# A change to a kernel

A Trainium2 kernel in raw Bass. Each change is traced through the code before it is run; then its result is given, and at the end why.

## The inputs

From the reference program:

~~~python
kernel_name = 'mk_hybrid_d1_jaxref_r8_fc5d6f'
~~~

The reference program's inputs, by name, type and shape:

~~~text
L0_attn_a_x: float32 [1, 2048, 128]
L0_attn_a_adaptive_scale: float32 [16]
L0_attn_a_Wq: float32 [1024, 128]
L0_attn_a_bq: float32 [1024]
L0_attn_a_Wk: float32 [1024, 128]
L0_attn_a_bk: float32 [1024]
L0_attn_a_Wv: float32 [1024, 128]
L0_attn_a_bv: float32 [1024]
L0_attn_a_Wo: float32 [128, 1024]
L0_attn_a_bo: float32 [128]
L0_attn_a_gamma: float32 [128]
L0_attn_a_beta: float32 [128]
L0_attn_b_w_aq: float32 [128, 8, 128]
L0_attn_b_w_ak: float32 [128, 8, 128]
L0_attn_b_w_av: float32 [128, 8, 128]
L0_attn_b_w_ao: float32 [8, 128, 128]
L0_ffn_W1: float32 [128, 512]
L0_ffn_b1: float32 [512]
L0_ffn_W2: float32 [512, 128]
L0_ffn_b2: float32 [128]
~~~

## The kernel

This version passes the check below. Parts that the changes do not touch are left out, as marked.

~~~python
from contextlib import ExitStack
import numpy as np
import concourse.bass as bass
from concourse import mybir
F32 = mybir.dt.float32
F32R = mybir.dt.float32r
F16 = mybir.dt.float16
I32 = mybir.dt.int32
ALU = mybir.AluOpType
ACT = mybir.ActivationFunctionType
X_AXIS = mybir.AxisListType.X
P = 128
T = 2048
D = 128
TILES = T // P
BLK = 512
BLOCKS = T // BLK
BT = BLK // P
EPS = 1e-5
HA, DA = 16, 64
SCALE_A = DA ** -0.5
ITER_A = HA // 2
UNITS_A = 2 * BLOCKS
STEPS_A = TILES // 2
G_A = UNITS_A * STEPS_A
SLOTS_A = 4
# ... lines 27 to 30 left out
WV_AT = 2 * DA + 1
BV_AT = WV_AT + DA
WCOL = BV_AT + DA
V1_AT = 2
V2_AT = V1_AT + DA
VCOL = V2_AT + DA
HB, DB = 8, 128
VB = DB + 1
ITER_B = HB // 2
UNITS_B = 2 * BLOCKS
MASKED = -1e30
INTER = 512
CH = INTER // P
# ... lines 44 to 49 stand in the diff
G_B = 2 * sum(steps_b(q) for q in range(BLOCKS))
def ring_items_a(ul, step, first, last):
    hs, qb = divmod(ul, BLOCKS)
    ahead, at = (1, 2 * step + 4) if step < 6 else (2, 2 * step - 12)
    items = []
    if step == 6 and not (last and ul + 1 == UNITS_A):
        items += [("rows", 1)]
    if not (last and ul + ahead >= UNITS_A):
        items += [("max", ahead, at), ("max", ahead, at + 1)]
# ... lines 59 to 71 left out
    hs, qb = divmod(ul, BLOCKS)
# ... lines 73 to 92 left out
    hs, qb = divmod(ul, BLOCKS)
# ... lines 94 to 101 left out
ROWS_LEAD = BLOCKS + 2 + 16
# ... lines 103 to 118 left out
def build(nc, x, adaptive_scale, Wq, bq, Wk, bk, Wv, bv, Wo, bo, gamma, beta,
          w_aq, w_ak, w_av, w_ao, W1, b1, W2, b2, rope_cos, rope_sin, out):
    ctx = ExitStack()
    with ctx:
        def sb(name, shape, dt=F32):
            return ctx.enter_context(nc.sbuf_tensor(name, shape, dt))
        def pb(name, shape):
            return ctx.enter_context(nc.psum_tensor(name, shape, F32))
        def sem(name):
            return ctx.enter_context(nc.semaphore(name))
        X = sb("X", [P, TILES, D])
        XN = sb("XN", [P, TILES, D])
        XNT = sb("XNT", [P, T])
        VP = sb("VP", [P, 2, TILES, VCOL], F16)
        PAB = sb("PAB", [P, 2 * TILES * VB])
        RAW = sb("RAW", [P, 4 * HA * DA])
# ... lines 135 to 143 stand in the diff
        W1s = sb("W1s", [P, INTER])
        W2s = sb("W2s", [P, CH, D])
        ident = sb("ident", [P, P])
        rowmask = sb("rowmask", [AUX, BT, P])
        bo_b = sb("bo_b", [P, D])
# ... lines 149 to 158 left out
        negmax = sb("negmax", [P, BT])
        negparts = sb("negparts", [P, AUX])
        rden = sb("rden", [P, BT])
        ones_f = sb("ones_f", [P, P])
        vsum = sb("vsum", [P, 1])
        vbound = sb("vbound", [P, 1])
# ... lines 165 to 170 stand in the diff
        QL = [sb(f"QL{i}", [P, T], F32R) for i in range(2)]
        ident_r = sb("ident_r", [P, P], F32R)
        later_keys = sb("later_keys", [P, P], F32R)
        later_keys_t = sb("later_keys_t", [P, P], F32R)
        ones_r = sb("ones_r", [AUX, P], F32R)
        MROW = sb("MROW", [AUX, 2, BLK], F32R)
        wqk_raw = RAW[:, 0:HA * P].rearrange("p (h c) -> p h c", c=P)
        wv_raw = RAW[:, HA * P:HA * P + HA * DA].rearrange("p (j c) -> p j c", c=P)
        wo_raw = RAW[:, HA * P + HA * DA:HA * P + 2 * HA * DA].rearrange("p (j c) -> p j c", c=P)
        braw = F[0:HA, 1, 0:P]
        sraw = F[:, 1, P:P + HA]
        WQK = SHARED[:, 0:HA * WCOL].rearrange("p (h c) -> p h c", c=WCOL)
        WoT = SHARED[:, HA * WCOL:HA * WCOL + 8 * D].rearrange("p (j c) -> p j c", c=D)
        A2 = SHARED[:, HA * WCOL + 8 * D:HA * WCOL + 8 * D + T].rearrange("p (t c) -> p t c", c=D)
        COS = SHARED[:, 0:T]
        SIN = SHARED[:, T:2 * T]
        WAO = SHARED[:, 2 * T:2 * T + HB * D].rearrange("p (h c) -> p h c", c=D)
        WQKB = RAW[:, 0:HB * 2 * DB].rearrange("p (h a c) -> p h a c", a=2, c=DB)
        WVB = RAW[:, HB * 2 * DB:HB * 3 * DB].rearrange("p (h c) -> p h c", c=DB)
        half_ab = SLOTS_A * BLK
        PA = PAB[:, 0:half_ab].bitcast(F16).rearrange("p (s q) -> p s q", s=SLOTS_A)
        PB = PAB[:, half_ab:2 * half_ab].bitcast(F16).rearrange("p (s q) -> p s q", s=SLOTS_A)
        VBS = PAB[:, :].rearrange("p (a t c) -> p a t c", a=2, c=VB)
        PRB = PR[:, 0, :].rearrange("p (s q) -> p s q", s=2)
        MB = VF
        SWAP = PR[:, 1, :].rearrange("p (s q) -> p s q", s=2)
        HID = [VP[:, :, :, :].rearrange("p a t c -> p (a t c)")[:, 0:2 * CH * BLK].bitcast(F32),
               PAB[:, 0:CH * BLK]]
        HID = [h.rearrange("p (j q) -> p j q", j=CH) for h in HID]
        mask_raw = F[:, 0, 0:2 * P].rearrange("p (a c) -> p a c", a=2)
        ST = [pb(f"ST{i}", [P, 2 * BLK]) for i in range(2)]
        RING = [pb(f"RING{i}", [P, BLK]) for i in range(2)]
        OO = pb("OO", [P, 2 * BLK])
        O = [OO[:, 0:BLK], OO[:, BLK:2 * BLK]]
        RING3 = [RING[0], RING[1], O[1]]
        QUARTER = [ST[i // 2][:, (i % 2) * BLK:(i % 2 + 1) * BLK] for i in range(4)]
        SB = [QUARTER[0], QUARTER[1]]
        OB = [(O[0], QUARTER[2]), (O[1], QUARTER[3])]
        x_in = [sem(f"x_in{b}") for b in range(BLOCKS)]
        w_in = sem("w_in")
# ... lines 211 to 214 left out
        const_r = sem("const_r")
# ... lines 216 to 219 left out
        rstd_ready = sem("rstd_ready")
        y_applied = sem("y_applied")
        y_ready = sem("y_ready")
        xn_ready = sem("xn_ready")
        xnt_put = sem("xnt_put")
# ... lines 225 to 230 stand in the diff
        wt_act = sem("wt_act")
        wt_dve = sem("wt_dve")
        ones_set = sem("ones_set")
        parts_moved = [sem(f"parts_moved{i}") for i in range(2)]
# ... lines 235 to 247 left out
        def phase(n):
# ... lines 249 to 255 left out
            s.max_ready = sem(f"max_ready_{n}")
# ... lines 257 to 259 left out
            s.exps = sem(f"exps_{n}")
# ... lines 261 to 263 left out
        sa, sbb = phase("a"), phase("b")
# ... lines 265 to 267 left out
        block = ctx.enter_context(nc.Block())
        @block.sync
        def _(sp):
            xin = x[0].rearrange("(t p) c -> p t c", p=P)
            for b in range(BLOCKS):
                sp.dma_start(X[:, b * BT:(b + 1) * BT, :], xin[:, b * BT:(b + 1) * BT, :]).then_inc(x_in[b], 16)
            sp.dma_start(wqk_raw[0:DA, :, :], Wq.rearrange("(h d) c -> d h c", d=DA)).then_inc(w_in, 16)
            sp.dma_start(wqk_raw[DA:P, :, :], Wk.rearrange("(h d) c -> d h c", d=DA)).then_inc(w_in, 16)
            sp.dma_start(braw[:, 0:DA], bq.rearrange("(h d) -> h d", d=DA)).then_inc(w_in, 16)
            sp.dma_start(braw[:, DA:P], bk.rearrange("(h d) -> h d", d=DA)).then_inc(w_in, 16)
            sp.dma_start(sraw, adaptive_scale.partition_broadcast(P)).then_inc(w_in, 16)
            sp.dma_start(wv_raw, Wv.rearrange("(j p) c -> p j c", p=P)).then_inc(vw_in, 16)
            sp.dma_start(wo_raw, Wo.rearrange("p (j c) -> p j c", c=P)).then_inc(vw_in, 16)
            sp.dma_start(WQK[:, :, BV_AT:WCOL], bv.rearrange("(h d) -> h d", d=DA).partition_broadcast(P)
                         ).then_inc(vw_in, 16)
            for dst, src in ((bo_b, bo), (gamma_b, gamma), (beta_b, beta), (b2_b, b2)):
                sp.dma_start(dst[:, :], src.partition_broadcast(P)).then_inc(c_in, 16)
            sp.dma_start(b1c[:, :], b1.rearrange("(j p) -> p j", p=P), allow_slow_non_contiguous=True
                         ).then_inc(fw_in, 16)
            sp.dma_start(W1s[:, :], W1).then_inc(fw_in, 16)
            sp.dma_start(W2s[:, :, :], W2.rearrange("(j p) n -> p j n", p=P)).then_inc(fw_in, 16)
            wait(sp, wt_put, 8)
            sp.dma_start(WQKB[:, :, 0, :], w_aq).then_inc(bweights, 16)
            sp.dma_start(WQKB[:, :, 1, :], w_ak).then_inc(bweights, 16)
            sp.dma_start(WVB, w_av).then_inc(bweights, 16)
            def move_parts(hs, blk, item, scores_before):
# ... lines 294 to 304 stand in the diff
                head = g // STEPS_A // BLOCKS
                for n, item in ITEMS_A[g]:
                    if item[0] == "project":
                        move_parts((head + 1) % 2, item[1], n, head * BLOCKS * STEPS_A)
            wait(sp, sa.ring_taken, END_A)
            sp.dma_start(COS, rope_cos).then_inc(bweights, 16)
            sp.dma_start(SIN, rope_sin).then_inc(bweights, 16)
            sp.dma_start(WAO, w_ao.rearrange("h d m -> d h m")).then_inc(bweights, 16)
            oout = out[0].rearrange("(t p) c -> p t c", p=P)
            for b in range(BLOCKS):
                wait(sp, x_ready, BLOCKS + b + 1)
                sp.dma_start(oout[:, b * BT:(b + 1) * BT, :], X[:, b * BT:(b + 1) * BT, :]).then_inc(out_done, 16)
            wait(sp, out_done, 16 * BLOCKS)
        @block.gpsimd
        def _(pool):
            tick = [0]
            def link(ins):
                tick[0] += 1
                ins.then_inc(pchain, 1)
                pool.wait_ge(pchain, tick[0])
            link(pool.memset(ident[:, :], 0.0))
            pool.affine_select(out=ident[:, :], in_=ident[:, :], compare_op=ALU.not_equal, fill=1.0, base=0,
                               pattern=[[-1, P]], channel_multiplier=1).then_inc(consts, 1)
            link(pool.memset(mask_raw, 0.0))
# ... lines 329 to 332 left out
            link(pool.memset(rowmask[:, :, :], 0.0))
            for half in range(2):
                ins = pool.affine_select(out=rowmask[:, :, :], in_=rowmask[:, :, :], compare_op=ALU.not_equal,
                                         fill=1.0, base=-half * BT, pattern=[[-1, BT], [0, P]],
                                         channel_multiplier=1)
                if half == 0:
# ... lines 339 to 350 stand in the diff
                vp = VP[:, hs, half * 8:half * 8 + 8, :]
                vf = VF[:, half, :].rearrange("p (t c) -> p t c", c=DA)
                pool.wait_ge(v_high, index + 1)
                pool.tensor_tensor(vp[:, :, V2_AT:VCOL], vf, vp[:, :, V1_AT:V2_AT], ALU.subtract
                                   ).then_inc(v_ready, 1)
            def p_low(step, g):
                pool.wait_ge(sa.exps, g + 1)
                wait(pool, sa.pv, g - SLOTS_A + 1)
                s = step % SLOTS_A
                pool.tensor_tensor(PB[:, s, :], PR[:, step % 2, :], PA[:, s, :], ALU.subtract
                                   ).then_inc(p_low_ready, 1)
            for half in range(2):
                values_rest(0, half, half)
            pool.wait_ge(c_in, 64)
            pool.wait_ge(xnt_put, BLOCKS)
            pool.tensor_tensor(XN[:, :, :], XN[:, :, :], bo_b[:, :].unsqueeze(1).broadcast_to((P, TILES, D)),
                               ALU.add).then_inc(xbo, 1)
            pool.tensor_tensor(X[:, :, :], X[:, :, :], beta_b[:, :].unsqueeze(1).broadcast_to((P, TILES, D)),
                               ALU.add).then_inc(xbo, 1)
            for g in range(ITER_A * G_A):
                u, step = divmod(g, STEPS_A)
                head = u // BLOCKS
                if step == 0 and u % BLOCKS == 0 and head + 1 < HA:
                    pool.tensor_copy(WST[:, (head + 1) % 2, 0:WCOL], WQK[:, head + 1, :]).then_inc(sa.wst_ready, 1)
                for n, item in values_before(g, 2):
                    values_rest((head + 1) % 2, item[1], (head + 1) * 2 + item[1])
                p_low(step, g)
            for b in range(BLOCKS):
                pool.wait_ge(y_applied, b + 1)
                y = XN[:, b * BT:(b + 1) * BT, :]
                pool.tensor_tensor(y, y, gamma_b[:, :].unsqueeze(1).broadcast_to((P, BT, D)), ALU.mult
                                   ).then_inc(y_ready, 1)
            pool.wait_ge(bweights, 16 * 6)
            def stage_b(par, head):
                pool.tensor_copy(WST[:, par, 0:2 * DB], WQKB[:, bass.ds(head, 1), :, :].rearrange(
                    "p z a c -> p (z a c)"))
                pool.tensor_copy(WST[:, par, 2 * DB:3 * DB], WVB[:, bass.ds(head, 1), :].rearrange(
                    "p z c -> p (z c)")).then_inc(sbb.wst_ready, 1)
            stage_b(0, 0)
            def rope_sum_b(j, item):
                pool.wait_ge(sbb.ring_taken, item + 1)
                s = j % 2
                pool.tensor_tensor(F[:, s, :], F[:, s, :], SWAP[:, s, :], ALU.add).then_inc(sbb.rope_summed, 1)
            def low_b(hs, j, index):
                q = slice(j // 2 * BLK, (j // 2 + 1) * BLK)
                high, low = ((QH, QL), (KH, KL))[j % 2]
                pool.wait_ge(sbb.high_ready, index + 1)
                pool.tensor_tensor(low[hs][:, q], F[:, j % 2, :], high[hs][:, q].bitcast(F32),
# ... lines 399 to 406 left out
            def heads_b(it, first=False, last=False):
                k = SKIP if first else 0
                for ul in range(UNITS_B):
                    hs, qb = divmod(ul, BLOCKS)
                    head = it * 2 + hs + 1
                    if qb == 0 and not (last and hs == 1):
                        stage_b(1 - hs, head)
                    for step in range(steps_b(qb)):
                        for item in ring_items_b(ul, step, first, last):
                            if item[0] == "project":
                                rope_sum_b(item[1], LEAD_B - SKIP + it * RING_B + k)
                                low_b(1 - hs, item[1], head * 2 * BLOCKS + item[1])
# ... lines 419 to 424 left out
        def _(act):
            def deviations(n):
                act.wait_ge(var_ready, n + 1)
                slot = n % SLOTS_LN
                act.activation(std[:, slot, :], meanvar[:, slot, :, 1], ACT.Sqrt, bias=eps[:, :]
                               ).then_inc(std_ready, 1)
            def transposed_block(n, bank):
                act.wait_ge(xnt_put, n + 1)
                b = n % BLOCKS
                act.activation(XNT[:, b * BLK:(b + 1) * BLK], bank, ACT.Copy).then_inc(xnt_ready, 1)
# ... lines 435 to 440 stand in the diff
            act.activation(PR[:, 1, :].rearrange("p (h c) -> p h c", c=DA), WQK[:, :, BV_AT:WCOL], ACT.Square,
                           scale=0.125).then_inc(squared, 1)
            for i in range(4, 8):
                act.wait_ge(wt_put, i + 1)
                if i == 4:
                    act.wait_ge(vscale_ready, 2)
                bank = QUARTER[i % 4]
                src4 = bank.rearrange("p (a c) -> p a c", c=P)
                if i < 6:
                    ins = act.activation(WQK[:, (i - 4) * 8:(i - 3) * 8, WV_AT:BV_AT],
                                         bank.rearrange("p (a c) -> p a c", c=DA), ACT.Copy, scale=vup[:, 0:1])
                else:
                    ins = act.activation(WoT[:, (i - 6) * 4:(i - 6) * 4 + 4, :], src4, ACT.Copy,
                                         scale=vdown[:, 0:1])
                ins.then_inc(wt_act, 1)
            for b in range(BLOCKS):
                transposed_block(b, O[b % 2][:, :])
            def values_first(hs, half, item):
                vp = VP[:, hs, half * 8:half * 8 + 8, :]
                vf = VF[:, half, :].rearrange("p (t c) -> p t c", c=DA)
                act.wait_ge(sa.ring_taken, item + 1)
                act.activation(vp[:, :, V1_AT:V2_AT], vf, ACT.Copy).then_inc(v_high, 1)
            for half in range(2):
                values_first(0, half, BLOCKS + half)
            for g in range(ITER_A * G_A):
# ... lines 466 to 474 stand in the diff
                for j in range(CH):
                    n = (r * BLOCKS + b) * CH + j
                    act.wait_ge(hid_put, n + 1)
                    wait(act, ffn_put, r * BLOCKS + b - 1)
                    act.activation(HID[b % 2][:, j, :], QUARTER[j], ACT.Relu, bias=b1c[:, j:j + 1]
# ... lines 480 to 496 left out
            def high_part_b(hs, j, index, scores_before):
# ... lines 498 to 500 left out
                high = (QH, KH)[j % 2]
                act.activation(high[hs][:, q], F[:, j % 2, :], ACT.Copy).then_inc(sbb.high_ready, 1)
# ... lines 503 to 514 left out
            def exps_b(it, first=False, last=False):
# ... lines 516 to 518 left out
                for ul in range(UNITS_B):
# ... lines 520 to 522 left out
                    for step in range(n):
# ... lines 524 to 526 left out
                        act.activation(PRB[:, step % 2, c0:BLK], SB[step % 2][:, c0:BLK], ACT.Exp,
                                       scale=1.0 / DB).then_inc(sbb.exps, 1)
# ... lines 529 to 533 left out
                        if step + 2 < n or spread is not None:
                            act.wait_ge(sbb.exps, g)
                        if step + 2 < n:
                            fill(step % 2, ul % 2, max(0, step + 2 - BT * qb) * P)
                        elif spread is not None:
# ... lines 539 to 560 left out
        def _(dve):
            tick = [0]
            def link(ins):
                ins.then_inc(chain, 1)
                tick[0] += 1
                dve.wait_ge(chain, tick[0])
            def statistics(n, b, src):
                for i in range(BT):
                    ins = dve.bn_stats(stats[:, i, :], src[:, b * BT + i, :])
                link(ins)
# ... lines 571 to 573 left out
            def normalise(n, b, src=X, signal=xn_ready):
# ... lines 575 to 578 left out
                for i in range(BT):
                    ins = dve.tensor_scalar(XN[:, b * BT + i, :], src[:, b * BT + i, :], meanvar[:, slot, i, 0:1],
                                            rstd[:, slot, i:i + 1], ALU.subtract, ALU.mult)
                ins.then_inc(signal, 1)
            dve.memset(eps[:, :], EPS)
            dve.memset(ones_f[:, :], 1.0)
            dve.memset(ones_r[:, :].bitcast(F32), 1.0).then_inc(const_r, 1)
# ... lines 586 to 589 left out
                    dve.wait_ge(x_in[b + 1], 16)
                    dve.wait_ge(var_ready, b + 1)
                    statistics(b + 1, b + 1, X)
                normalise(b, b)
            dve.wait_ge(consts, 3)
# ... lines 595 to 601 stand in the diff
                link(dve.tensor_scalar(vbound[:, :], RING[0][:, 0:1], 1e-30, 1e35, ALU.max, ALU.min))
                link(dve.tensor_scalar(vexp[:, :].bitcast(I32), vbound[:, :].bitcast(I32), 1, 0x7F800000,
                                       ALU.arith_shift_right, ALU.bitwise_and))
                dve.tensor_scalar(vup[:, :].bitcast(I32), vexp[:, :].bitcast(I32), -1.0, float(204 << 23),
                                  ALU.mult, ALU.add).then_inc(vscale_ready, 1)
                dve.tensor_scalar(vdown[:, :].bitcast(I32), vexp[:, :].bitcast(I32), 1.0, float(50 << 23),
# ... lines 608 to 633 stand in the diff
                wait(dve, v_ready, index - 1)
                dve.tensor_tensor(VF[:, half, :].rearrange("p (t c) -> p t c", c=DA),
                                  bank[:, :].rearrange("p (t c) -> p t c", c=DA),
                                  WST[:, hs, BV_AT:WCOL].unsqueeze(1).broadcast_to((P, 8, DA)),
                                  ALU.add).then_inc(sa.ring_taken, 1)
            def take_max(s, bank, item, qt, c, width, chunks, last):
                dve.wait_ge(s.ring_put, item + 1)
                dve.reduce_max(maxes[:, qt, c:c + 1], bank[:, 0:width], X_AXIS).then_inc(s.ring_taken, 1)
                if last:
                    dve.wait_ge(s.ring_taken, item + 1)
                    link(dve.tensor_reduce(negmax[:, :], maxes[:, :, 0:chunks], X_AXIS, ALU.max, negate=True))
# ... lines 645 to 659 stand in the diff
                rows = bank[0:count, 0:P].unsqueeze(1).broadcast_to((count, BT, P))
                dve.tensor_tensor(dst.rearrange("p (a c) -> p a c", c=P), rows, rowmask[0:count, :, :],
                                  ALU.mult).then_inc(s.ring_taken, 1)
            def take_turned(s, bank, item):
                dve.wait_ge(s.ring_put, item + 1)
                dve.tensor_copy(AT[:, :], bank[:, :]).then_inc(s.ring_taken, 1)
            def take_output(s, bank, item, acc, qb):
                dve.wait_ge(s.ring_put, item + 1)
                a = acc[:, qb * BT:(qb + 1) * BT, :]
                dve.tensor_tensor(a, a, bank[:, :].rearrange("p (a c) -> p a c", c=D),
                                  ALU.add).then_inc(s.ring_taken, 1)
            def normalise_a(ul, units_done):
# ... lines 672 to 674 left out
                link(dve.reciprocal(rden[:, :], o[:, :, 0]))
                dve.tensor_tensor(A2[:, qb * BT:(qb + 1) * BT, hs * DA:(hs + 1) * DA], o[:, :, V1_AT:V2_AT],
                                  rden[:, :].unsqueeze(2).broadcast_to((P, BT, DA)), ALU.mult
                                  ).then_inc(a2_ready, 1)
            for blk in range(BLOCKS):
                take_projected_a(0, blk, RING3[blk % 3], blk, blk // 2)
            for half in range(2):
                take_values_a(0, half, RING3[(BLOCKS + half) % 3], BLOCKS + half, half)
# ... lines 683 to 693 stand in the diff
                head, qb = divmod(u, BLOCKS)
                if step == LAG_A and u:
                    normalise_a((u - 1) % UNITS_A, u)
# ... lines 697 to 706 stand in the diff
                        take_values_a((head + 1) % 2, item[1], bank, n, (head + 1) * 2 + item[1])
                    elif item[0] == "turned":
                        take_turned(sa, bank, n)
                    else:
                        take_output(sa, bank, n, XN, (qb - 1) % BLOCKS)
            def settle(*places):
                for i in places:
                    what, b = SETTLE[i]
                    if what == "x":
                        a = X[:, b * BT:(b + 1) * BT, :]
                        dve.wait_ge(y_ready, b + 1)
                        link(dve.tensor_tensor(a, a, XN[:, b * BT:(b + 1) * BT, :], ALU.add))
# ... lines 719 to 732 left out
            take_turned(sa, RING3[(END_A - 2) % 3], END_A - 2)
            normalise_settled(4)
            take_output(sa, RING3[(END_A - 1) % 3], END_A - 1, XN, BLOCKS - 1)
# ... lines 736 to 740 left out
            def take_ffn(r, b):
                dve.wait_ge(ffn_put, r * BLOCKS + b + 1)
                a = X[:, b * BT:(b + 1) * BT, :]
                link(dve.tensor_tensor(a, a, O[1][:, :].rearrange("p (a c) -> p a c", c=D), ALU.add))
                dve.tensor_tensor(a, a, b2_b[:, :].unsqueeze(1).broadcast_to((P, BT, D)), ALU.add
                                  ).then_inc(x_ready, 1)
            def take_projected_b(j, bank, item, index):
# ... lines 748 to 751 left out
                half = DB // 2
                dve.tensor_tensor(F[:, s, :], r[:, :], COS[:, q], ALU.mult)
                dve.tensor_tensor(SWAP[0:half, s, :], r[half:P, :], SIN[0:half, q], ALU.mult)
                dve.tensor_tensor(SWAP[half:P, s, :], r[0:half, :], SIN[half:P, q], ALU.mult
                                  ).then_inc(sbb.ring_taken, 1)
            def normalise_b(ul, steps_done):
# ... lines 758 to 761 left out
                link(dve.reciprocal(rden[:, 3:4], fourth[:, DB:VB]))
                dve.tensor_tensor(AB[:, 0:3, :], o[:, :, 0:DB], rden[:, 0:3].unsqueeze(2).broadcast_to((P, 3, DB)),
                                  ALU.mult)
                dve.tensor_scalar(AB[:, 3, :], fourth[:, 0:DB], rden[:, 3:4], None, ALU.mult
# ... lines 766 to 770 left out
            for b in range(BLOCKS):
# ... lines 772 to 777 left out
                if b >= 2:
                    for j in (2 * b - 4, 2 * b - 3):
                        take_projected_b(j, RING[j % 2], j, j)
# ... lines 781 to 788 left out
            for i in range(BT):
                n = 3 * BLOCKS + i
                take_max(sbb, RING[n % 2], n, i, 0, (i + 1) * P, 1, i == BT - 1)
            take_rows(sbb, RING[(n + 1) % 2], n + 1, MROW[:, 0, :])
            for i, (qt, c) in enumerate(max_items_b(1)):
                n = LEAD_B - 2 - 2 * BT + i
                take_max(sbb, RING[n % 2], n, qt, c, BLK if c < 1 else (qt + 1) * P, 2, i == 2 * BT - 1)
            take_rows(sbb, RING[(LEAD_B - 2) % 2], LEAD_B - 2, MROW[:, 1, :])
# ... lines 797 to 800 left out
            take_spread(0, RING[(LEAD_B - 1) % 2], LEAD_B - 1, 0)
            def body_b(it, first=False, last=False):
                k = SKIP if first else 0
                done = it * G_B
                for ul in range(UNITS_B):
                    hs, qb = divmod(ul, BLOCKS)
                    u = it * UNITS_B + ul
                    for step in range(steps_b(qb)):
                        if step == 1 and not (first and ul == 0):
                            normalise_b((ul - 1) % UNITS_B, done)
                        for item in ring_items_b(ul, step, first, last):
                            n = LEAD_B - SKIP + it * RING_B + k
                            bank = RING[(LEAD_B - SKIP + k) % 2]
# ... lines 814 to 820 left out
                            elif item[0] == "rows":
                                take_rows(sbb, bank, n, MROW[:, item[1] % 2, :])
                            elif item[0] == "spread":
                                take_spread(item[1] % 2, bank, n, done)
                            elif item[0] == "project":
                                take_projected_b(item[1], bank, n, (it * 2 + hs + 1) * 2 * BLOCKS + item[1])
                            elif item[0] == "values":
                                take_values_b(1 - hs, item[1], bank, n)
                            elif item[0] == "turned":
# ... lines 830 to 848 left out
            take_turned(sbb, RING[n % 2], n)
            normalise(4 * BLOCKS + 1, 1)
            take_output(sbb, RING[(n + 1) % 2], n + 1, X, BLOCKS - 1)
# ... lines 852 to 858 left out
        def _(pe):
            def turn_block(n, b, bank):
                for i in range(BT):
                    ins = pe.transpose(bank[:, i * P:(i + 1) * P], XN[:, b * BT + i, :], ident[:, :])
# ... lines 863 to 886 stand in the diff
                wait(pe, xnt_ready, b - 1)
                turn_block(b, b, O[b % 2])
            def claim(s, item):
                wait(pe, s.ring_taken, item - 1)
            def claim_a(item):
                wait(pe, sa.ring_taken, item - RINGS_A + 1)
            def project_a(hs, blk, item, head):
                claim_a(item)
                pe.wait_ge(sa.wst_ready, head + 1)
                pe.matmul(RING3[item % 3][:, :], WST[:, hs, 0:P], XNT[:, blk * BLK:(blk + 1) * BLK], start=True,
                          stop=True).then_inc(sa.ring_put, 1)
            def values_a(hs, half, item, head):
                claim_a(item)
                for t in range(8):
                    m = half * 8 + t
                    ins = pe.matmul(RING3[item % 3][:, t * DA:(t + 1) * DA], XNT[:, m * P:(m + 1) * P],
                                    WST[:, hs, WV_AT:BV_AT], start=True, stop=True)
                ins.then_inc(sa.ring_put, 1)
            def max_a(unit, i, item):
                head, qb = divmod(unit, BLOCKS)
                if i == 0 and qb == 0:
                    for moved in parts_moved:
                        pe.wait_ge(moved, (head + 1) * (BLOCKS // 2) * MOVES * 16)
# ... lines 910 to 916 stand in the diff
                pe.wait_ge(sa.max_ready, unit + 1)
                pe.transpose(RING3[item % 3][0:BT, 0:P], negparts[:, 0:BT], ident[:, :]).then_inc(sa.ring_put, 1)
            def rows(s, bank, item, unit):
                claim(s, item)
                pe.wait_ge(s.max_ready, unit + 1)
                pe.transpose(bank[0:AUX, 0:P], negparts[:, :], ident[:, :]).then_inc(s.ring_put, 1)
            def turned(s, bank, item, src, units_done):
                claim(s, item)
                pe.wait_ge(s.o_taken, units_done)
                for i in range(BT):
                    ins = pe.transpose(bank[:, i * P:(i + 1) * P], src[:, i, :], ident[:, :])
                ins.then_inc(s.ring_put, 1)
            def output(s, bank, item, w, adjacent=True):
                claim(s, item)
                if adjacent:
                    pe.wait_ge(s.ring_taken, item)
                for i in range(BT):
# ... lines 934 to 940 stand in the diff
            for half in range(2):
                values_a(0, half, BLOCKS + half, 0)
            pe.wait_ge(consts, 4)
            for i in range(16):
                max_a(0, i, BLOCKS + 2 + i)
            rows_a(ROWS_LEAD, 0)
            for i in range(4):
                max_a(1, i, ROWS_LEAD + 1 + i)
            def pv_a(g, j):
# ... lines 950 to 956 left out
                for qt in range(BT):
                    at = j * BLK + qt * P
                    high, low = PA[:, step % SLOTS_A, at:at + P], PB[:, step % SLOTS_A, at:at + P]
                    o = O[0][:, qt * V2_AT:(qt + 1) * V2_AT]
                    pe.matmul(o, high, v[:, 0:V2_AT], start=(m == 0 and qt == 0), stop=False, skip_group_check=True)
                    pe.matmul(o[:, V1_AT:V2_AT], high, v[:, V2_AT:VCOL], start=False, stop=False,
                              skip_group_check=True)
                    ins = pe.matmul(o, low, v[:, 0:V2_AT], start=False, stop=(m == TILES - 1),
# ... lines 965 to 967 left out
            def output_a(item, turned_item, pair):
                claim_a(item)
                pe.wait_ge(sa.ring_taken, turned_item + 1)
                for i in range(BT):
                    ins = pe.matmul(RING3[item % 3][:, i * D:(i + 1) * D], AT[:, i * P:(i + 1) * P], WoT[:, pair, :],
                                    start=True, stop=True)
                ins.then_inc(sa.ring_put, 1)
            def turned_a(item, qb, units_done):
                claim_a(item)
                pe.wait_ge(a2_ready, units_done)
                for i in range(BT):
                    ins = pe.transpose(RING3[item % 3][:, i * P:(i + 1) * P], A2[:, qb * BT + i, :], ident[:, :])
                ins.then_inc(sa.ring_put, 1)
            rows_item, turned_item = ROWS_LEAD, None
            def ring_item_a(n, item, u):
                nonlocal rows_item, turned_item
                head, qb = divmod(u, BLOCKS)
                if item[0] == "max":
                    max_a(u + item[1], item[2], n)
                elif item[0] == "rows":
                    rows_a(n, u + 1)
                    rows_item = n
                elif item[0] == "project":
                    project_a((head + 1) % 2, item[1], n, head + 1)
                elif item[0] == "values":
                    values_a((head + 1) % 2, item[1], n, head + 1)
                elif item[0] == "turned":
# ... lines 995 to 998 left out
            for g in range(ITER_A * G_A):
                u, step = divmod(g, STEPS_A)
                head, qb = divmod(u, BLOCKS)
                hs = head % 2
                q = slice(qb * BLK, (qb + 1) * BLK)
                if step == 0:
                    pe.wait_ge(sa.ring_taken, rows_item + 1)
                wait(pe, sa.exps, g - 1)
# ... lines 1007 to 1014 stand in the diff
                for n, item in items[:before]:
                    ring_item_a(n, item, u)
                if g >= LAG_A:
                    if step == LAG_A and qb == 0:
                        pe.wait_ge(v_ready, head * 2 + 2)
# ... lines 1020 to 1032 left out
            def hidden(r, b):
                pe.wait_ge(xnt_ready, (1 if r == 0 else 3) * BLOCKS + b + 1)
                for j in range(CH):
                    wait(pe, hid_ready, (r * BLOCKS + b - 1) * CH + j + 1)
                    pe.matmul(QUARTER[j], W1s[:, j * P:(j + 1) * P], XNT[:, b * BLK:(b + 1) * BLK], start=True,
# ... lines 1038 to 1061 left out
            def project_b(hs, j, bank, item, head):
                claim(sbb, item)
                pe.wait_ge(sbb.wst_ready, head + 1)
                blk = j // 2
                pe.matmul(bank[:, :], WST[:, hs, (j % 2) * DB:(j % 2 + 1) * DB], XNT[:, blk * BLK:(blk + 1) * BLK],
                          start=True, stop=True).then_inc(sbb.ring_put, 1)
            def values_b(hs, part, bank, item, head):
# ... lines 1069 to 1074 left out
            def max_b(hs, qb, i, c, bank, item, head):
                if (i, c) == (0, 0):
                    pe.wait_ge(sbb.operands_ready, head * 2 * BLOCKS + 2 * (qb + 1))
                claim(sbb, item)
                width = BLK if c < qb else (i + 1) * P
                at = qb * BLK + i * P
                if c == qb:
                    pe.matmul(bank[:, i * P:(i + 1) * P], ident_r[:, :], later_keys[:, :], start=True, stop=True)
                pe.matmul(bank[:, 0:width], QH[hs][:, at:at + P], KH[hs][:, c * BLK:c * BLK + width],
# ... lines 1084 to 1115 left out
            def pv_b(ul, step, g, half):
                qb = ul % BLOCKS
                if half == 0:
                    pe.wait_ge(sbb.exps, g + 1)
                for qt in range(max(2 * half, step - BT * qb), 2 * half + 2):
                    bank, at = (OB[ul % 2][0], qt * VB) if qt < 3 else (OB[ul % 2][1], 0)
# ... lines 1122 to 1126 left out
            def body_b(it, first=False, last=False):
                k = SKIP if first else 0
                g = it * G_B
                for ul in range(UNITS_B):
                    hs, qb = divmod(ul, BLOCKS)
                    u = it * UNITS_B + ul
                    head = it * 2 + hs
                    for step in range(steps_b(qb)):
                        pe.wait_ge(sbb.filled, g + 1)
                        keys = slice(step * P, (step + 1) * P)
# ... lines 1137 to 1210 left out
def rope_tables():
    half = DB // 2
# ... lines 1213 to 1234 left out
~~~

## The check

Each version is built for the chip and then run in the instruction-level simulator with its race detector on. The run must end, and the outputs must be finite and agree with the reference within bounds. A version can fail by a data race, a semaphore race, a deadlock, NaN or inf, wrong values, a read of memory that it has not written, or a refusal by the build. The simulator fills memory that was never written with NaN and refuses most reads of bytes that still belong to an earlier tile.

## Change 1, to the kernel above

~~~diff
--- before.py
+++ after.py
@@ -44,6 +44,7 @@
 SETTLE = [("y", 0), ("y", 1), ("y", 2), ("x", 0), ("x", 1), ("y", 3), ("x", 2), ("x", 3)]
 SLOTS_LN = 8
 LIFT = float(np.log(2.0 ** 8))
+ROW_UNIT = 2.0 ** 15
 AUX = 2 * BT
 def steps_b(qb):
     return BT * (qb + 1)
@@ -135,9 +136,21 @@
         PR = sb("PR", [P, 2, 2 * BLK])
         VF = sb("VF", [P, 2, BLK])
         F = sb("F", [P, 2, BLK])
-        HS = sb("HS", [P, 2, BLK])
+        HS = sb("HS", [P, 2, BLK], F16)
+        LS = sb("LS", [P, 2, BLK], F16)
         WST = sb("WST", [P, 2, 3 * DB])
-        score_scale = sb("score_scale", [P, HA, 2])
+        score0 = sb("score0", [P, HA])
+        biases = sb("biases", [P, HA])
+        bias_squares = sb("bias_squares", [P, HA])
+        qk_sums = sb("qk_sums", [P, HA])
+        qk_parts = sb("qk_parts", [P, 2, HA])
+        qk_bound = sb("qk_bound", [P, 2, HA])
+        qk_exp = sb("qk_exp", [P, 2, HA])
+        qk_up = sb("qk_up", [P, 2, HA])
+        qk_down = sb("qk_down", [P, 2, HA])
+        qk_table = sb("qk_table", [P, HA, 2])
+        exp_scale = sb("exp_scale", [P, HA])
+        lifts = sb("lifts", [P, HA])
         AT = sb("AT", [P, BLK])
         AB = sb("AB", [P, BT, DB])
         SHARED = sb("SHARED", [P, max(HA * WCOL + 8 * D + T, 2 * T + HB * D)])
@@ -165,6 +178,9 @@
         vexp = sb("vexp", [P, 1])
         vup = sb("vup", [P, 1])
         vdown = sb("vdown", [P, 1])
+        with ExitStack() as first_use:
+            KH16, KL16, QH16, QL16 = ([first_use.enter_context(nc.sbuf_tensor(f"{name}16_{i}", [P, T], F16))
+                                       for i in range(2)] for name in ("KH", "KL", "QH", "QL"))
         KH = [sb(f"KH{i}", [P, T], F32R) for i in range(2)]
         KL = [sb(f"KL{i}", [P, T], F32R) for i in range(2)]
         QH = [sb(f"QH{i}", [P, T], F32R) for i in range(2)]
@@ -225,6 +241,9 @@
         xnt_ready = sem("xnt_ready")
         wt_put = sem("wt_put")
         squared = sem("squared")
+        bias_put = sem("bias_put")
+        qk_summed = sem("qk_summed")
+        qk_total_put = sem("qk_total_put")
         vsum_ready = sem("vsum_ready")
         vtotal_put = sem("vtotal_put")
         vscale_ready = sem("vscale_ready")
@@ -294,11 +313,11 @@
                 sp.wait_ge(sa.ring_taken, item + 1)
                 wait(sp, sa.scores, scores_before)
                 q = slice(blk * BLK, (blk + 1) * BLK)
-                high, low = HS[:, blk % 2, :], F[:, blk % 2, :]
-                for dst, src in ((KH[hs][0:DA, q], high[DA:P, :]), (KH[hs][DA:P, q], high[DA:P, :]),
-                                 (QL[hs][0:DA, q], high[0:DA, :]), (QL[hs][DA:P, q], low[0:DA, :]),
-                                 (QH[hs][DA:P, q], high[0:DA, :]), (KL[hs][DA:P, q], low[DA:P, :])):
-                    sp.dma_start(dst.bitcast(F32), src).then_inc(parts_moved[blk % 2], 16)
+                high, low = HS[:, blk % 2, :], LS[:, blk % 2, :]
+                for dst, src in ((KH16[hs][0:DA, q], high[DA:P, :]), (KH16[hs][DA:P, q], high[DA:P, :]),
+                                 (QL16[hs][0:DA, q], high[0:DA, :]), (QL16[hs][DA:P, q], low[0:DA, :]),
+                                 (QH16[hs][DA:P, q], high[0:DA, :]), (KL16[hs][DA:P, q], low[DA:P, :])):
+                    sp.dma_start(dst, src).then_inc(parts_moved[blk % 2], 16)
             for blk in range(BLOCKS):
                 move_parts(0, blk, blk, 0)
             for g in range(ITER_A * G_A):
@@ -339,12 +358,12 @@
                     link(ins)
             ins.then_inc(consts, 1)
             for i in range(2):
-                pool.memset(QH[i][0:DA, :].bitcast(F32), 0.0)
-                link(pool.memset(KL[i][0:DA, :].bitcast(F32), 0.0))
-                ins = pool.memset(KL[i][0:AUX, :].bitcast(F32), 1.0)
+                pool.memset(QH16[i][0:DA, :], 0.0)
+                link(pool.memset(KL16[i][0:DA, :], 0.0))
+                ins = pool.memset(KL16[i][0:BT, :], ROW_UNIT)
             ins.then_inc(consts, 1)
             pool.wait_ge(wt_act, 4)
-            pool.wait_ge(wt_dve, 5)
+            pool.wait_ge(wt_dve, 4)
             pool.tensor_copy(WST[:, 0, 0:WCOL], WQK[:, 0, :]).then_inc(sa.wst_ready, 1)
             pool.memset(VP[:, :, :, 0:V1_AT], 1.0).then_inc(ones_set, 1)
             def values_rest(hs, half, index):
@@ -435,6 +454,10 @@
             act.wait_ge(const_r, 1)
             for b in range(BLOCKS):
                 deviations(b)
+            act.wait_ge(w_in, 80)
+            for half in range(2):
+                act.activation(PAB[:, half * 8 * P:(half + 1) * 8 * P].rearrange("p (h c) -> p h c", c=P),
+                               wqk_raw[:, half * 8:half * 8 + 8, :], ACT.Square, scale=16.0).then_inc(squared, 1)
             act.wait_ge(vw_in, 48)
             act.activation(PR[:, 0, :].rearrange("p (j c) -> p j c", c=P), wv_raw, ACT.Square, scale=16.0
                            ).then_inc(squared, 1)
@@ -466,9 +489,12 @@
                 u, step = divmod(g, STEPS_A)
                 wait(act, p_low_ready, g - 1)
                 act.wait_ge(sa.scores, g + 1)
-                act.activation(PR[:, step % 2, :], ST[step % 2][:, :], ACT.Exp)
+                head = u // BLOCKS
+                scale = exp_scale[:, head:head + 1]
+                act.activation(PR[:, step % 2, :], ST[step % 2][:, :], ACT.Exp, scale=scale)
                 wait(act, sa.pv, g - SLOTS_A + 1)
-                act.activation(PA[:, step % SLOTS_A, :], ST[step % 2][:, :], ACT.Exp).then_inc(sa.exps, 1)
+                act.activation(PA[:, step % SLOTS_A, :], ST[step % 2][:, :], ACT.Exp, scale=scale
+                               ).then_inc(sa.exps, 1)
                 for n, item in values_before(g, 1):
                     values_first((u // BLOCKS + 1) % 2, item[1], n)
             def relus(r, b):
@@ -595,7 +621,42 @@
             dve.tensor_copy(ident_r[:, :], ident[:, :])
             dve.tensor_copy(later_keys[:, :], mask_raw[:, 0, :])
             dve.tensor_copy(later_keys_t[:, :], mask_raw[:, 1, :]).then_inc(const_r, 1)
-            dve.wait_ge(squared, 2)
+            def bound_heads():
+                dve.memset(qk_parts[:, :, :], 0.0)
+                dve.wait_ge(w_in, 80)
+                link(dve.tensor_scalar(score0[:, :], sraw, SCALE_A, None, ALU.mult))
+                dve.wait_ge(bias_put, 1)
+                dve.tensor_tensor(biases[0:DA, :], RING[1][0:DA, 0:HA], score0[0:DA, :], ALU.mult)
+                link(dve.tensor_copy(biases[DA:P, :], RING[1][DA:P, 0:HA]))
+                dve.scalar_tensor_tensor(bias_squares[:, :], biases[:, :], 2.0, biases[:, :], ALU.mult, ALU.mult)
+                dve.wait_ge(squared, 2)
+                link(dve.tensor_reduce(qk_sums[:, :], PAB[:, 0:HA * P].rearrange("p (h c) -> p h c", c=P), X_AXIS,
+                                       ALU.add))
+                for _ in range(2):
+                    link(dve.tensor_tensor(qk_sums[0:DA, :], qk_sums[0:DA, :], score0[0:DA, :], ALU.mult))
+                dve.tensor_tensor(qk_parts[0:DA, 0, :], qk_sums[0:DA, :], bias_squares[0:DA, :], ALU.add
+                                  ).then_inc(qk_summed, 1)
+                dve.tensor_tensor(qk_parts[DA:P, 1, :], qk_sums[DA:P, :], bias_squares[DA:P, :], ALU.add
+                                  ).then_inc(qk_summed, 1)
+            def scale_heads():
+                dve.wait_ge(qk_total_put, 1)
+                total = RING[0][:, 2 * HA:4 * HA].rearrange("p (a h) -> p a h", a=2)
+                link(dve.tensor_scalar(qk_bound[:, :, :], total, 4.0, 1e35, ALU.max, ALU.min))
+                link(dve.tensor_scalar(qk_exp[:, :, :].bitcast(I32), qk_bound[:, :, :].bitcast(I32), 1, 0x7F800000,
+                                       ALU.arith_shift_right, ALU.bitwise_and))
+                dve.tensor_scalar(qk_up[:, :, :].bitcast(I32), qk_exp[:, :, :].bitcast(I32), -1.0,
+                                  float(204 << 23), ALU.mult, ALU.add)
+                link(dve.tensor_scalar(qk_down[:, :, :].bitcast(I32), qk_exp[:, :, :].bitcast(I32), 1.0,
+                                       float(50 << 23), ALU.mult, ALU.add))
+                dve.tensor_tensor(qk_table[:, :, 0], qk_up[:, 0, :], score0[:, :], ALU.mult)
+                link(dve.tensor_copy(qk_table[:, :, 1], qk_up[:, 1, :]))
+                dve.tensor_tensor(exp_scale[:, :], qk_down[:, 0, :], qk_down[:, 1, :], ALU.mult)
+                dve.scalar_tensor_tensor(lifts[:, :], qk_up[:, 0, :], LIFT / ROW_UNIT, qk_up[:, 1, :], ALU.mult,
+                                         ALU.mult)
+                dve.tensor_tensor(WQK[0:DA, :, P], biases[0:DA, :], qk_up[0:DA, 0, :], ALU.mult)
+                link(dve.tensor_tensor(WQK[DA:P, :, P], biases[DA:P, :], qk_up[DA:P, 1, :], ALU.mult))
+            bound_heads()
+            dve.wait_ge(squared, 4)
             dve.tensor_reduce(vsum[:, :], PR[:, :, :], mybir.AxisListType.XY, ALU.add).then_inc(vsum_ready, 1)
             def power_of_two():
                 dve.wait_ge(vtotal_put, 1)
@@ -608,26 +669,20 @@
                                   ALU.mult, ALU.add).then_inc(vscale_ready, 1)
                 dve.wait_ge(vscale_ready, 2)
                 dve.tensor_scalar(WQK[:, :, BV_AT:WCOL], WQK[:, :, BV_AT:WCOL], vup[:, 0:1], None, ALU.mult)
-            dve.memset(score_scale[:, :, 1], 1.0)
-            dve.wait_ge(w_in, 80)
-            link(dve.tensor_scalar(score_scale[:, :, 0], sraw, SCALE_A, None, ALU.mult))
+            scale_heads()
             for i in range(4):
                 dve.wait_ge(wt_put, i + 1)
                 dve.tensor_tensor(WQK[:, i * 4:i * 4 + 4, 0:P].rearrange("p h (a c) -> p h a c", c=DA),
                                   QUARTER[i].rearrange("p (h a c) -> p h a c", a=2, c=DA),
-                                  score_scale[:, i * 4:i * 4 + 4, :].unsqueeze(3).broadcast_to((P, 4, 2, DA)),
+                                  qk_table[:, i * 4:i * 4 + 4, :].unsqueeze(3).broadcast_to((P, 4, 2, DA)),
                                   ALU.mult).then_inc(wt_dve, 1)
             power_of_two()
-            dve.wait_ge(wt_put, 9)
-            dve.tensor_copy(WQK[DA:P, :, P], QUARTER[0][DA:P, 0:HA])
-            dve.tensor_tensor(WQK[0:DA, :, P], QUARTER[0][0:DA, 0:HA], score_scale[0:DA, :, 0], ALU.mult
-                              ).then_inc(wt_dve, 1)
             def take_projected_a(hs, blk, bank, item, batch):
                 dve.wait_ge(sa.ring_put, item + 1)
                 wait(dve, parts_moved[blk % 2], batch * MOVES * 16)
                 bias = WST[:, hs, P:P + 1]
-                link(dve.tensor_scalar(HS[:, blk % 2, :].bitcast(F32R), bank[:, :], bias, None, ALU.add))
-                dve.scalar_tensor_tensor(F[:, blk % 2, :].bitcast(F32R), bank[:, :], bias, HS[:, blk % 2, :],
+                link(dve.tensor_scalar(HS[:, blk % 2, :], bank[:, :], bias, None, ALU.add))
+                dve.scalar_tensor_tensor(LS[:, blk % 2, :], bank[:, :], bias, HS[:, blk % 2, :],
                                          ALU.add, ALU.subtract).then_inc(sa.ring_taken, 1)
             def take_values_a(hs, half, bank, item, index):
                 dve.wait_ge(sa.ring_put, item + 1)
@@ -645,15 +700,15 @@
                     link(dve.tensor_copy(negparts[:, 0:BT].bitcast(F32R), negmax[:, :]))
                     dve.tensor_tensor(negparts[:, BT:AUX], negmax[:, :], negparts[:, 0:BT],
                                       ALU.subtract).then_inc(s.max_ready, 1)
-            def take_max_a(bank, item, i):
+            def take_max_a(bank, item, i, head):
                 dve.wait_ge(sa.ring_put, item + 1)
                 dve.reduce_max(maxes[:, i // BLOCKS, i % BLOCKS:i % BLOCKS + 1], bank[:, :], X_AXIS
                                ).then_inc(sa.ring_taken, 1)
                 if i == 15:
                     dve.wait_ge(sa.ring_taken, item + 1)
                     link(dve.tensor_reduce(negmax[:, :], maxes[:, :, :], X_AXIS, ALU.max, negate=True))
-                    dve.tensor_scalar(negparts[:, 0:BT].bitcast(F32R), negmax[:, :], LIFT, None, ALU.add
-                                      ).then_inc(sa.max_ready, 1)
+                    dve.tensor_scalar(negparts[:, 0:BT], negmax[:, :], 1.0 / ROW_UNIT, lifts[:, head:head + 1],
+                                      ALU.mult, ALU.add).then_inc(sa.max_ready, 1)
             def take_rows(s, bank, item, dst):
                 dve.wait_ge(s.ring_put, item + 1)
                 count = BT if s is sa else AUX
@@ -683,11 +738,11 @@
             dve.wait_ge(consts, 4)
             for i in range(16):
                 n = BLOCKS + 2 + i
-                take_max_a(RING3[n % 3], n, i)
-            take_rows(sa, RING3[ROWS_LEAD % 3], ROWS_LEAD, QH[0][0:BT, 0:BLK])
+                take_max_a(RING3[n % 3], n, i, 0)
+            take_rows(sa, RING3[ROWS_LEAD % 3], ROWS_LEAD, QH16[0][0:BT, 0:BLK])
             for i in range(4):
                 n = ROWS_LEAD + 1 + i
-                take_max_a(RING3[n % 3], n, i)
+                take_max_a(RING3[n % 3], n, i, 0)
             dve.wait_ge(xbo, 2)
             for g in range(ITER_A * G_A):
                 u, step = divmod(g, STEPS_A)
@@ -697,10 +752,10 @@
                 for n, item in ITEMS_A[g]:
                     bank = RING3[n % 3]
                     if item[0] == "max":
-                        take_max_a(bank, n, item[2])
+                        take_max_a(bank, n, item[2], (u + item[1]) // BLOCKS)
                     elif item[0] == "rows":
                         nhead, nqb = divmod(u + 1, BLOCKS)
-                        take_rows(sa, bank, n, QH[nhead % 2][0:BT, nqb * BLK:(nqb + 1) * BLK])
+                        take_rows(sa, bank, n, QH16[nhead % 2][0:BT, nqb * BLK:(nqb + 1) * BLK])
                     elif item[0] == "project":
                         take_projected_a((head + 1) % 2, item[1], bank, n, (head + 1) * (BLOCKS // 2) + item[1] // 2)
                     elif item[0] == "values":
@@ -863,24 +918,25 @@
                 ins.then_inc(xnt_put, 1)
             pe.wait_ge(consts, 1)
             pe.wait_ge(w_in, 80)
-            for i in range(9):
+            pe.transpose(RING[1][:, 0:HA], braw, ident[0:HA, 0:HA]).then_inc(bias_put, 1)
+            for i in range(8):
                 if i == 4:
+                    pe.wait_ge(const_r, 1)
+                    pe.wait_ge(qk_summed, 2)
+                    pe.matmul(RING[0][:, 2 * HA:4 * HA], ones_f[:, :], qk_parts[:, :, :].rearrange("p a h -> p (a h)"),
+                              start=True, stop=True).then_inc(qk_total_put, 1)
+                    pe.wait_ge(wt_dve, 1)
                     pe.wait_ge(vw_in, 48)
                     pe.wait_ge(vsum_ready, 1)
                     pe.matmul(RING[0][:, 0:1], ones_f[:, :], vsum[:, :], start=True, stop=True
                               ).then_inc(vtotal_put, 1)
-                if 4 <= i < 8:
+                if i >= 4:
                     pe.wait_ge(wt_dve, i - 3)
-                elif i == 8:
-                    pe.wait_ge(wt_act, 1)
                 bank = QUARTER[i % 4]
-                if i == 8:
-                    ins = pe.transpose(bank[:, 0:HA], braw, ident[0:HA, 0:HA])
-                else:
-                    src = (wqk_raw, wqk_raw, wqk_raw, wqk_raw, wv_raw, wv_raw, wo_raw, wo_raw)[i]
-                    at = (i if i < 4 else i % 2) * 4
-                    for j in range(4):
-                        ins = pe.transpose(bank[:, j * P:(j + 1) * P], src[:, at + j, :], ident[:, :])
+                src = (wqk_raw, wqk_raw, wqk_raw, wqk_raw, wv_raw, wv_raw, wo_raw, wo_raw)[i]
+                at = (i if i < 4 else i % 2) * 4
+                for j in range(4):
+                    ins = pe.transpose(bank[:, j * P:(j + 1) * P], src[:, at + j, :], ident[:, :])
                 ins.then_inc(wt_put, 1)
             for b in range(BLOCKS):
                 pe.wait_ge(xn_ready, b + 1)
@@ -910,7 +966,7 @@
                 claim_a(item)
                 qt, c = divmod(i, BLOCKS)
                 at = qb * BLK + qt * P
-                pe.matmul(RING3[item % 3][:, :], QL[head % 2][:, at:at + P], KH[head % 2][:, c * BLK:(c + 1) * BLK],
+                pe.matmul(RING3[item % 3][:, :], QL16[head % 2][:, at:at + P], KH16[head % 2][:, c * BLK:(c + 1) * BLK],
                           start=True, stop=True).then_inc(sa.ring_put, 1)
             def rows_a(item, unit):
                 claim_a(item)
@@ -934,7 +990,7 @@
                     ins = pe.matmul(bank[:, i * D:(i + 1) * D], AT[:, i * P:(i + 1) * P], w, start=True, stop=True)
                 ins.then_inc(s.ring_put, 1)
             pe.wait_ge(wt_act, 4)
-            pe.wait_ge(wt_dve, 5)
+            pe.wait_ge(wt_dve, 4)
             for blk in range(BLOCKS):
                 pe.wait_ge(xnt_ready, blk + 1 if blk < 2 else BLOCKS)
                 project_a(0, blk, blk, 0)
@@ -1007,8 +1063,8 @@
                 for j in range(2):
                     keys = slice((2 * step + j) * P, (2 * step + j + 1) * P)
                     tile = ST[step % 2][:, j * BLK:(j + 1) * BLK]
-                    pe.matmul(tile, KH[hs][:, keys], QL[hs][:, q], start=True, stop=False)
-                    ins = pe.matmul(tile, KL[hs][:, keys], QH[hs][:, q], start=False, stop=True)
+                    pe.matmul(tile, KH16[hs][:, keys], QL16[hs][:, q], start=True, stop=False)
+                    ins = pe.matmul(tile, KL16[hs][:, keys], QH16[hs][:, q], start=False, stop=True)
                 ins.then_inc(sa.scores, 1)
                 items = ITEMS_A[g]
                 before = max(2, sum(item[0] in ("rows", "max") for n, item in items))
~~~

### Trace

1. Hunks in order.
 - `ROW_UNIT = 2.0 ** 15` is added.
 - HS becomes F16 and LS (F16) is new. `score_scale` gives way to twelve small tiles.
 - KH16, KL16, QH16 and QL16 (two [P, T] F16 each) are allocated in a stack that closes before KH, KL, QH and QL are allocated.
 - Semaphores bias_put, qk_summed and qk_total_put are new.
 - `move_parts` copies F16 parts to the F16 buffers.
 - Pool memsets the F16 buffers. Its wait `wt_dve, 5` becomes 4.
 - ACT adds two squares into PAB, so `squared` reaches 4. Exp gets `scale=exp_scale`.
 - DVE gains `bound_heads` and `scale_heads`. The old bias tail after `power_of_two()` and its fifth wt_dve increment go.
 - `take_max_a` uses lifts, and rows go to QH16.
 - PE moves the bias transpose to RING[1], adds a total into RING[0] columns 32:64, drops i == 8, and waits wt_dve 4. Its score matmuls use the F16 buffers.

2. Space. HS plus LS is 2048 + 2048 bytes against 4096 before. The small tiles add 6 × 64 + 6 × 128 = 1152 bytes and drop 128. The F16 buffers take 8 × 4096 = 32768 bytes, released and then covered by eight F32R buffers of 8192. The visible large tiles come to about 203 KB of about 212,800 bytes, and the small ones add roughly 2 KB. Growth is about 1 KiB and fits.

3. Does the aliasing break anything? If the freed bytes are reused in order, KH[0] covers both KH16, KH[1] both KL16, KL[0] both QH16 and KL[1] both QL16. Phase B writes these only after projecting from an XNT built on attention A's full output, through y, the normalisations and the FFN. All phase A score matmuls precede that chain. The memsets name the new F16 tensors, partitions 0:64. The DMAs fill 64:128 of KL16 and QH16, and all of KH16 and QL16. `max_a` waits for both `parts_moved` before the first read. Closed.

4. Do the fp16 ranges hold? The squares use scale 16, so `qk_sums` is 256·ΣW², twice 128·ΣW², which matches a normalised row with squared norm at most 128. Adding 2b² makes the total a bound on the squared norm of q (with score0 applied twice) and of k. For a total in [2^e, 2^(e+1)), the shift leaves (127+e)>>1, and `204 << 23` minus it gives 2^(14−e/2) for even e. Scaled q stays below 2^14.5, under fp16's 65504. The lower clamp 4.0 makes each up at most 2^13, so lifts is at most 2^26·5.55/2^15, about 11400. The row maximum over 2^15 is at most 2^14. Their sum fits. `exp_scale` is down0·down1, the exact inverse of up0·up1. The row term is negmax/2^15 + lift, times KL16's 2^15. Its rounding is common to a whole softmax row and cancels. The integer arithmetic uses multiples of 2^23, exact in fp32. Values close.

5. PE and DVE order in the prologue. PE writes RING[1] and increments bias_put. DVE waits bias_put 1, then squared 2, and increments qk_summed twice. PE at i = 4 waits qk_summed 2 and writes RING[0][:, 32:64]. DVE meanwhile waits squared 4, increments vsum_ready, and enters `scale_heads` on qk_total_put. ACT supplies all four squares without needing PE: two after `w_in` 80 and two after `vw_in` 48. There is no cycle.

6. Could PE's second RING[0] matmul meet DVE's read of the totals in the same bank? PE runs `pe.wait_ge(wt_dve, 1)` before it. DVE increments wt_dve only after `scale_heads`, whose read of `total` is linked. Closed.

7. PE later writes RING[0] in `project_a(0, 0, 0, 0)` after wt_act 4 and wt_dve 4. `power_of_two` reads RING[0][:, 0:1] after wt_dve 4. Is that read finished? ACT runs `act.wait_ge(vscale_ready, 2)` at i == 4, before any wt_act increment. vscale_ready follows the linked read, so wt_act 4 covers it. Closed.

8. The removed tail carried the fifth wt_dve. What did it cover? `power_of_two` ends with:
 `dve.wait_ge(vscale_ready, 2)`
 `dve.tensor_scalar(WQK[:, :, BV_AT:WCOL], WQK[:, :, BV_AT:WCOL], vup[:, 0:1], None, ALU.mult)`
 This instruction has no increment. Formerly two bias instructions followed it on DVE and the last did `.then_inc(wt_dve, 1)`, the fifth. Now the four wt_dve increments all sit in the loop before `power_of_two()` is called, and the next DVE lines only define functions.

9. Who reads those bytes next? Pool does:
 `pool.wait_ge(wt_act, 4)`
 `pool.wait_ge(wt_dve, 4)`
 `pool.tensor_copy(WST[:, 0, 0:WCOL], WQK[:, 0, :])`
 WCOL is 257 and BV_AT is 193, so the copy reads columns 193:257 of head 0, which DVE rewrites in place. Does wt_act 4 order it? wt_act starts once vscale_ready reaches 2, which happens before the DVE multiply is issued. From there ACT waits only on PE's wt_put. PE waits on wt_dve 1 to 4, all earlier than the multiply. So neither semaphore counts its completion.

10. Does any later link help? DVE's next increment is in `take_projected_a`, which waits on PE's ring_put. PE's `project_a` needs `sa.wst_ready` 1, which Pool gives after this very copy. Pool has no other wait in between. The Trainium skill's overview says engines run in parallel and synchronise only through semaphores. The pair is a DVE write and a Pool read of the same SBUF bytes with no path between them. Even if ACT's four activations often outlast the 1024-element multiply, the order is not established; where it loses, head 0's value bias would be copied unscaled or half written.

11. Remaining places. ACT's squares in PAB are read by the linked reduce, long before the first Exp writes PA. ACT reads `exp_scale` after scores, which descend from wt_dve. The RING[1] bias reads end before later PE writes, since wt_dve 4 follows the linked copy. Score operands are F16 on both sides in SBUF, accumulating in fp32 PSUM, which is legal. None of these fails.

12. Ranking. One fault stands: the unsignalled scaling of WQK's bias columns against Pool's copy to WST. It lacks ordering on every schedule, and a race detector is expected to report it in the prologue, before any output could be judged wrong. The forecast is a data race.

Verdict before the run: it fails with a data race (chance of passing: 5 in 100).

### Result

The version failed with a data race.

~~~text
RaceCondition: Single-core race (core 0)
READ(SHARED) without proper synchronization with prior op WRITE(SHARED) which is DVE instruction #88, but this READ is only synchronized with DVE instructions through #87.
Prior Instruction I-7260 : DVE TensorScalarPtr wait:S[vscale_ready]>=2 out=[dt.float32@SHARED_set+193:[[7184, 128], [257, 16], [1, 64]]] in=[dt.float32@SHARED_set+193:[[7184, 128], [257, 16], [1, 64]], dt.float32@vup_set:[[1, 128], [1, 1]]] op0=AluOpType.mult reverse0=False op1=AluOpType.bypass reverse1=False apply_transpose=False is_tensor_scalar_addr=False is_scalar_tensor_tensor=False is_tensor_tensor_scan=False negate_second_output=False 
Current Instruction I-626 :  PL TensorCopy wait:S[wt_dve]>=4 out=[dt.float32@WST_set:[[768, 128], [1, 257]]] in=[dt.float32@SHARED_set:[[7184, 128], [1, 257]]]  update:S[wst_ready_a]++1
~~~

## Trying a fix

Steps 8 to 10 found this. The WRITE is DVE instruction #88 on `SHARED` from column 193, the scaling by `vup`; the READ is Pool's 257-column copy under `wt_dve` >= 4, ordered only through #87. The multiply needs a completion increment that Pool counts.

~~~diff
--- before.py
+++ after.py
@@ -364,5 +364,5 @@
             ins.then_inc(consts, 1)
             pool.wait_ge(wt_act, 4)
-            pool.wait_ge(wt_dve, 4)
+            pool.wait_ge(wt_dve, 5)
             pool.tensor_copy(WST[:, 0, 0:WCOL], WQK[:, 0, :]).then_inc(sa.wst_ready, 1)
             pool.memset(VP[:, :, :, 0:V1_AT], 1.0).then_inc(ones_set, 1)
@@ -669,5 +669,6 @@
                                   ALU.mult, ALU.add).then_inc(vscale_ready, 1)
                 dve.wait_ge(vscale_ready, 2)
-                dve.tensor_scalar(WQK[:, :, BV_AT:WCOL], WQK[:, :, BV_AT:WCOL], vup[:, 0:1], None, ALU.mult)
+                dve.tensor_scalar(WQK[:, :, BV_AT:WCOL], WQK[:, :, BV_AT:WCOL], vup[:, 0:1], None, ALU.mult
+                                  ).then_inc(wt_dve, 1)
             scale_heads()
             for i in range(4):
~~~

The fifth `wt_dve` increment now marks the multiply's completion, and Pool counts it before its copy. DVE reaches it after `vtotal_put`, which PE gives without Pool, so no cycle arises. PE's wait for 4 stays safe: the fifth increment follows the fourth, and PE reads `WST` only behind `wst_ready`. No space is added. The remaining risk is a fault the early stop hid, in the reused F16 buffers or the fp16 arithmetic. Chance of passing: 84 in 100.

The patched version passed the check.

The pass confirms the patched order in the simulator, with PE's wait left at 4; the patched version was not run on a chip. It cures the fault and gives up only the overlap of Pool's copy with the multiply. The forecast's "without Pool" is too strong: PE first waits `pe.wait_ge(consts, 1)`, which Pool gives. Pool does so before its own wait for 5, so there is still no cycle. The printed code shows no other place to mend.

## Why change 1 failed

The rule is that a read on one engine must be ordered after the completion of another engine's compute write: by a wait that counts that write or a later compute instruction or drain of the same in-order queue, or by a chain of such waits. It follows from the code and the message, with the overview that the trace cites. Before the change, two later DVE bias instructions protected the multiply, the last giving the fifth increment for Pool.

On a chip the hazard is real, but actual harm is unclear, since ACT may usually outlast the multiply (not run).

The trace in hindsight. The forecast was right, by the true cause; steps 8 to 10 decided it. The recount holds: 193 and 257 for the columns, 1024 elements for the multiply, 1152 bytes of small tiles, about 11400 for lifts. The patched version's pass settles, for the simulator and the inputs of the check, the doubts on fp16 range, aliasing, space and the order of the two totals in RING[0], since those lines are unchanged there. It also exercises the later reuse of RING[0] and RING[1] by `project_a` behind PE's waits for `wt_act` 4 and `wt_dve` 4, as steps 7 and 11 argued. Step 3's order through phase B rests partly on left-out lines. The remark in step 10 that the activations often outlast the multiply is a timing guess.

To carry over. When a change removes or moves an instruction that increments a semaphore, or lowers a wait on it, list every earlier uncounted write on that engine which that increment also covered, and find the semaphore that now orders each against its reader or next writer on another engine.
